# A change to a kernel

A Trainium2 kernel in raw Bass. Each change is traced through the code before it is run; then its result is given, and at the end why.

## The inputs

The reference program's inputs, by name, type and shape:

~~~text
x: float32 [2, 1024, 256]
cond_1024: float32 [2, 256]
L0_cond_weight: float32 [256, 256]
L0_ffn_W_in: float32 [256, 1024]
L0_ffn_b_in: float32 [1024]
L0_ffn_W_out: float32 [1024, 256]
L0_ffn_b_out: float32 [256]
L1_cond_W_f: float32 [256, 256]
L1_cond_b_f: float32 [256]
L1_cond_W_i: float32 [256, 256]
L1_cond_b_i: float32 [256]
L1_cond_W_h: float32 [256, 256]
L1_cond_b_h: float32 [256]
L1_ffn_gate_weight: float32 [8, 256]
L1_ffn_shared_gate_up: float32 [1876, 256]
L1_ffn_shared_down: float32 [256, 938]
L1_ffn_experts_gate_up: float32 [8, 1876, 256]
L1_ffn_experts_down: float32 [8, 256, 938]
~~~

## The kernel

This version passes the check below. Parts that the changes do not touch are left out, as marked.

~~~python
import concourse.bass as bass
from concourse import mybir
from contextlib import ExitStack
F32 = mybir.dt.float32
F16 = mybir.dt.float16
BF16 = mybir.dt.bfloat16
I32 = mybir.dt.int32
U32 = mybir.dt.uint32
ALU = mybir.AluOpType
ACT = mybir.ActivationFunctionType
AX = mybir.AxisListType
ABSMAX = bass.bass_isa.ReduceOp.absmax
P = 128
BATCH, SEQ, D = 2, 1024, 256
TOK = BATCH * SEQ
DC = D // P
FF = 1024
FC = FF // P
E = 8
TOPK = 2
I = 938
IC = -(-I // P)
HALF = I // 2
PAIRS = 2 * DC
DU = IC * D // PAIRS
PAIR = I + DU
SHIFT = PAIR
EW = PAIRS * PAIR
BANK = 512
BLK = 512
NB = TOK // BLK
PAIRS_H = NB * FC // 2
T = TOK // P
JT = TOPK * TOK // P + E
KT = T + JT
RING = 5
ROUTED = (T - 1) // RING
LAST = (KT - 1) // RING
assert 1 + ROUTED * RING == T and 1 + LAST * RING == KT
ROW = D + 4
INV, WGT, DST = D, D + 1, D + 2
SLOTS = (JT + 1) * P
OUTR = TOK + P
SHARED_SLOT = E - 1
ROUND = 1.5 * 2.0 ** 23
ROUND256 = ROUND * 256
EPS = 1e-8
TINY = 1e-30
TOP = 2.0 ** 14
TOP_SUM = 2.0 ** 15
UNITS = 2 * PAIRS
STEP_UNITS = {2: range(0, 3), 3: range(3, 6), 4: range(6, UNITS)}
BESIDE = {6: [(0, 0)], 7: [(0, 1)], 9: [(0, 2)], 10: [(0, 3)], 11: [(0, 4), (1, 0)], 12: [(1, 1)], 13: [(1, 2)],
          14: [(1, 3)], 15: [(1, 4)]}
FIRST_LATE = 2
SPLIT_TO = ROUTED + E - FIRST_LATE
SENDS = {9 + n: range(8 * n, 8 * n + 8) for n in range(4)}
TURN = (6, 7)
LOGITS, CHOOSE, PLACE = 6, 8, 9
LOGIT_BANKS = (2, 1)
def adaln_ffn_moe(nc, x_t, cond_t, cond_w, w_in_t, w_out, bias, rec_w, gate_w, experts, out):
    moved = nc.dram_tensor("moved_rows", (SLOTS, ROW), F32, kind="Internal").ap()
    ctx = ExitStack()
    with ctx:
        def sb(name, shape, dt=F32):
            return ctx.enter_context(nc.sbuf_tensor(name, shape, dt))
        def sem(name):
            return ctx.enter_context(nc.semaphore(name))
        W = sb("weight_slots", [P, SHIFT + E * EW])
        Wh = W[:].bitcast(F16)
        def chunks(ap, c):
            return ap.rearrange("p (c n) -> p c n", c=c)
        def raw(e):
            return e * EW + SHIFT
        NX = DC * TOK
# ... lines 76 to 83 left out
        wout = chunks(W[:, at:at + FC * D], FC)
# ... lines 85 to 92 left out
        def hid(b, f):
            g = raw(5) - FC * TOK + (b * FC + f) * BLK
            return W[:, g:g + BLK]
        def hid_pair(m):
            g = raw(5) - FC * TOK + 2 * m * BLK
            return W[:, g:g + 2 * BLK]
        def hid_halves(m):
            g = raw(5) - FC * TOK + 2 * (m - 2) * BLK
            return Wh[:, 2 * g:2 * g + 4 * BLK].rearrange("p (q h n) -> p q h n", q=2, h=2)
        assert raw(5) - FC * TOK - 4 * BLK >= raw(1) + 2 * FC * D
        def gsum(b, c):
            g = at + b * BLK // SEQ * (T // BATCH * ROW) + (b % (SEQ // BLK) * DC + c) * BLK
            return W[:, g:g + BLK]
# ... lines 106 to 109 left out
        rt = chunks(W[:, a5:a5 + 8 * P], 8)
        top = W[:, a5 + 8 * P:a5 + 9 * P].rearrange("p (t n) -> p t n", t=T)
# ... lines 112 to 122 left out
        bia = sb("bia", [P, 16])
# ... lines 124 to 129 left out
        before = sb("before", [P, P], BF16)
        ones = sb("ones", [P, P], BF16)
        notfirst = sb("notfirst", [P, E, T])
        wstat = sb("wstat", [P, 8, FC])
        amax = sb("amax", [P, 44])
        sc = sb("sc", [P, 8])
        wtop = sb("wtop", [P, 4])
# ... lines 137 to 155 left out
        wscale = sb("wscale", [P, 2])
# ... lines 157 to 173 left out
        ps = ctx.enter_context(nc.psum_tensor("ps", [P, 8 * BANK], F32))
        def bank(b, a=0, n=BANK):
            return ps[:, b * BANK + a:b * BANK + a + n]
        def unit_views(slot, n):
            a = slot * EW + (n // 2 * PAIR + n % 2 * I)
            w = (I, DU)[n % 2]
            return W[:, bass.ds(a + SHIFT, w)], Wh[:, bass.ds(a * 2, w)], Wh[:, bass.ds(a * 2 + w, w)]
        ld_cond = sem("ld_cond")
        ld_bias = sem("ld_bias")
        ld_small = sem("ld_small")
        ld_win = sem("ld_win")
        ld_wout = sem("ld_wout")
# ... lines 186 to 203 left out
        wstat_ready = sem("wstat_ready")
# ... lines 205 to 208 left out
        mm1_done = sem("mm1_done")
        gelu_done = sem("gelu_done")
# ... lines 211 to 217 left out
        wtop_part = sem("wtop_part")
# ... lines 219 to 236 left out
        rows_ready = sem("rows_ready")
        logits_done = sem("logits_done")
        logits_kept = sem("logits_kept")
        shifted = sem("shifted")
        exp_done = sem("exp_done")
        chosen_ready = sem("chosen_ready")
        rank_done = sem("rank_done")
        ranks_kept = sem("ranks_kept")
        route_ready = sem("route_ready")
        weight_set = sem("weight_set")
        sent = sem("sent")
        owner_ready = sem("owner_ready")
        max_step = sem("max_step")
# ... lines 250 to 254 left out
        high_done = sem("high_done")
        low_done = sem("low_done")
        split_done = sem("split_done")
        xT_raw = sem("xT_raw")
        xT_ready = sem("xT_ready")
# ... lines 260 to 262 left out
        silu_ready = sem("silu_ready")
# ... lines 264 to 275 left out
        added = sem("added")
# ... lines 277 to 283 left out
        def _(sp):
# ... lines 285 to 289 left out
            sp.dma_start(win_raw, w_in_t).then_inc(ld_win, 16)
            sp.dma_start(bia[:], bias).then_inc(ld_bias, 16)
            sp.dma_start(wout, w_out).then_inc(ld_wout, 16)
            sp.dma_start(W[:, raw(SHARED_SLOT):raw(SHARED_SLOT) + EW], experts[E]).then_inc(ld_shared, 16)
            sp.dma_start(recw, rec_w).then_inc(ld_small, 16)
# ... lines 295 to 298 left out
            def load_expert(e):
                sp.dma_start(W[:, raw(e):raw(e) + EW], experts[e]).then_inc(ld_exp[e], 16)
# ... lines 301 to 308 left out
            def load_x(j, u):
                sp.dma_start(xin[:, u, :], moved[bass.ds(j * P, P), :]).then_inc(xin_ready[u], 16)
            def load_late(e):
                if e > FIRST_LATE:
                    sp.wait_ge(ld_late, 16 * (e - FIRST_LATE))
                sp.dma_start(W[:, raw(e):raw(e) + EW], experts[e]).then_inc(ld_late, 16)
            sp.wait_ge(hid_ready, BATCH * DC)
# ... lines 316 to 319 left out
            for j in range(RING):
                load_x(j, j)
            sp.wait_ge(xT_ready, T)
            sp.wait_ge(meta_ready, T)
            load_late(4)
            sp.wait_ge(owner_ready, 1)
            for j in range(RING, 3 * RING):
                sp.wait_ge(xT_ready, T + j - RING + 1)
                sp.wait_ge(meta_ready, T + j - RING + 1)
                load_x(j, j % RING)
# ... lines 330 to 347 left out
        def _(pool):
            G = nc.gpsimd
# ... lines 350 to 392 left out
            pool.wait_ge(wtop_part, 1)
            G.partition_all_reduce(wtop[:, 1:2], wtop[:, 0:1], P, ABSMAX).then_inc(wtop_all, 1)
            def full_max(v):
                pool.wait_ge(wmax_part, v + 1)
                pool.sem_inc(max_turn, 1)
                G.partition_all_reduce(all_max[:], own_max[:], P, ABSMAX).then_inc(wmax_all, 1)
# ... lines 399 to 405 left out
            full_max(0)
            def shared_high(units):
                pool.wait_ge(wscale_ready, 1)
                for n in units:
                    src, hi, _ = unit_views(SHARED_SLOT, n)
                    pool.wait_ge(low_done, n + 1)
                    G.tensor_scalar(hi, src, wscale[:, n % 2:n % 2 + 1], 0.0, ALU.mult, ALU.add).then_inc(high_done, 1)
            for n in range(1, NB * DC + 1):
                b, c = divmod(n - 1, DC)
# ... lines 415 to 424 left out
            def add(i, u):
                G.tensor_copy(idx[:, u:u + 1].bitcast(I32), dst[:, bass.ds(i, 1)]).then_inc(idx_ready, 1)
                pool.wait_ge(y_ready, i + 1)
                pool.wait_ge(added, (i + 2) * 16)
                pool.wait_ge(idx_ready, i + 1)
                pool.sem_inc(add_turn, 1)
                G.indirect_dma_start(out, bass.IndirectOffsetOnAxis(ap=idx[:, u:u + 1], axis=0), yb[:, u, :],
                                     None, compute_op=ALU.add).then_inc(added, 16)
            for k in range(T):
                if k == 2:
# ... lines 435 to 445 left out
                for n in SENDS.get(k, ()):
# ... lines 447 to 451 left out
                    G.indirect_dma_start(moved, bass.IndirectOffsetOnAxis(ap=slot_of[:, choice, t:t + 1], axis=0),
                                         rows[:, t, :], None).then_inc(sent, 16)
            for steps, splits in (((ROUTED, SPLIT_TO), True), ((SPLIT_TO, LAST), False)):
                with pool.Fori(*steps) as q:
# ... lines 456 to 462 left out
        def _(act):
            A = nc.scalar.activation
# ... lines 465 to 479 left out
                    act.wait_ge(wint_done, 2 * c + half + 1)
                    A(win_q[:, c, half * BANK:(half + 1) * BANK], bank(2 * c + half), ACT.Copy).then_inc(win_ready, 1)
            act.wait_ge(gsc_ready, 1)
            for b in range(NB):
                t = slice(b * BLK, (b + 1) * BLK)
                A(x0[:, :, t], x0[:, :, t], ACT.Identity, bias=big[:, 0:1], scale=sc[:, 2:3]).then_inc(xround, 1)
            for g in range(NB * FC):
                b, f = divmod(g, FC)
                act.wait_ge(mm1_done, g + 1)
                A(hid(b, f), bank((g + 4) % 8), ACT.Gelu, bias=b_in[:, f:f + 1],
                  scale=gsc[:, f:f + 1]).then_inc(gelu_done, 1)
            act.wait_ge(hsc_ready, 1)
            for m in range(PAIRS_H + 2):
# ... lines 493 to 500 left out
            def gates(n):
                b, c = divmod(n, DC)
                t = slice(b * BLK, (b + 1) * BLK)
                act.wait_ge(rec_done, n + 1)
                a = 3 * (n % 2)
                A(fgate[:, c, t], bank(a), ACT.Sigmoid, bias=b_rec[:, 0, c:c + 1])
                A(igate[:, c, t], bank(a + 1), ACT.Sigmoid, bias=b_rec[:, 1, c:c + 1])
                A(cand[:, c, t], bank(a + 2), ACT.Identity, bias=b_rec[:, 2, c:c + 1]).then_inc(gates_done, 1)
# ... lines 509 to 515 left out
            def drain_rows(t0):
                for t in range(t0, t0 + 4):
                    act.wait_ge(rowt_done, t0 + 4)
                    if t >= 4:
                        act.wait_ge(rows_ready, t - 3)
                    A(hrow[:, t % 4, :], bank(t // 2 % 2, t % 2 * D, D), ACT.Copy).then_inc(rows_raw, 1)
            drain_rows(0)
            drain_rows(4)
            gate_ps = ps[:, 0:2 * BANK].rearrange("p (b n) -> p b n", b=2)[:, :, 0:HALF]
            def silu_of(k, first=False):
                act.wait_ge(g_done, k + 1)
                act.wait_ge(meta_ready, k + 1)
                if not first:
                    act.wait_ge(h_ready, k)
                A(silu, gate_ps, ACT.Silu, scale=gup_inv[:, bass.ds(k, 1)]).then_inc(silu_ready, 1)
            def sum_h(k):
                act.wait_ge(h_ready, k + 1)
                A(work[:, 0:I], h, ACT.Abs, accum_out=h_inv[:, 0:1]).then_inc(h_summed, 1)
            def drain_y(i, u):
                act.wait_ge(d_done, i + 1)
                act.wait_ge(yscale_ready, i + 1)
                A(yb[:, u, :], bank(6, 0, D), ACT.Copy, scale=y_scale[:, bass.ds(i, 1)]).then_inc(y_ready, 1)
            def drain_x(k):
                act.wait_ge(xT_raw, k + 1)
                A(xT[:].rearrange("p s c t -> p (s c t)"), bank(7, 0, D).bitcast(F16), ACT.Copy).then_inc(xT_ready, 1)
            def high_h(k):
                act.wait_ge(t_done, k + 1)
                A(h_T[:, 0].rearrange("p c t -> p (c t)"), ps[:, 4 * BANK:6 * BANK], ACT.Copy).then_inc(hT_high, 1)
            def norm_h(k):
                act.wait_ge(h_step, k * 2 + 2)
                A(hn[:, 0:I], h, ACT.Copy, scale=h_inv[:, 2:3]).then_inc(hn_ready, 1)
            def high_halves(e, units):
                v = e + 1
                act.wait_ge(wscale_ready, v + 1)
                for n in units:
                    src, hi, _ = unit_views(e, n)
                    act.wait_ge(low_done, v * UNITS + (n + 1))
                    A(hi, src, ACT.Copy, scale=wscale[:, n % 2:n % 2 + 1]).then_inc(high_done, 1)
            drain_x(0)
            for u in range(4):
                act.wait_ge(stored[u], 16 * T // 4)
            for k in range(T):
                silu_of(k, k == 0)
                if k in TURN:
                    drain_rows(T // 2 + 4 * TURN.index(k))
                drain_x(k + 1)
                sum_h(k)
                if k == CHOOSE:
                    act.wait_ge(shifted, 1)
                    A(rt[:, 1, :], rt[:, 0, :], ACT.Exp).then_inc(exp_done, 1)
                if k >= 2:
                    if k >= 2 + RING:
                        act.wait_ge(added, (k + 1 - RING) * 16 + 16)
                    drain_y(k - 2, (k - 2) % RING)
                if k >= 1:
                    high_h(k - 1)
                if k == 0:
                    act.wait_ge(consts, 11)
                norm_h(k)
                for e, step in BESIDE.get(k, ()):
                    if step >= 2:
                        high_halves(e, STEP_UNITS[step])
            for steps, splits in (((ROUTED, SPLIT_TO), True), ((SPLIT_TO, LAST), False)):
                with act.Fori(*steps) as q:
                    for u in range(RING):
                        k = q * RING + (u + 1)
                        silu_of(k)
                        drain_x(q * RING + (u + 2))
                        sum_h(k)
                        act.wait_ge(added, (q * RING + (u + 3 - RING)) * 16)
                        drain_y(q * RING + (u - 1), (u - 1) % RING)
                        high_h(q * RING + u)
                        norm_h(k)
                        if splits and u >= 2:
                            high_halves(q - (ROUTED - FIRST_LATE), STEP_UNITS[u])
            act.wait_ge(added, 16 * (KT - RING + 1))
            drain_y(KT - 2, (KT - 2) % RING)
            high_h(KT - 1)
            act.wait_ge(added, 16 * (KT - RING + 2))
            drain_y(KT - 1, (KT - 1) % RING)
        @block.vector
        def _(dve):
            steps = [0]
            def then(ins):
                steps[0] += 1
                ins.then_inc(dve_step, 1)
                dve.wait_ge(dve_step, steps[0])
            V = nc.vector
            dve.wait_ge(ld_cond, 32)
# ... lines 605 to 612 left out
            V.reciprocal(dinv[:], dinv[:]).then_inc(dinv_ready, 1)
            def weight_scale(w, a):
                then(V.tensor_reduce(wstat[:, a, :], w, AX.X, ALU.max, apply_absolute_value=True))
                then(V.tensor_scalar(wstat[:, a, :], wstat[:, a, :], EPS, None, ALU.max))
                then(V.reciprocal(wstat[:, a + 1, :], wstat[:, a, :]))
                V.tensor_scalar(wstat[:, a + 2, :], wstat[:, a + 1, :], 127.0, None, ALU.mult)
                return V.tensor_scalar(wstat[:, a + 3, :], wstat[:, a, :], 1.0 / 127.0, None, ALU.mult)
# ... lines 620 to 625 left out
            then(V.tensor_scalar(win_raw, win_raw, ROUND + 127.0, ROUND - 128.0, ALU.min, ALU.max))
            V.tensor_scalar(win_raw, win_raw, ROUND, None, ALU.subtract).then_inc(winq_ready, 1)
            n = 0
            for b in range(NB):
                for c in range(DC):
                    n += 1
                    dve.wait_ge(x0_ready, n)
                    ins = V.tensor_reduce(amax[:, n - 1:n], x0[:, c, b * BLK:(b + 1) * BLK], AX.X, ALU.max,
                                          apply_absolute_value=True)
                    if n == 2:
                        dve.wait_ge(ld_wout, 16)
                        weight_scale(wout, 4).then_inc(wstat_ready, 1)
                        dve.wait_ge(wstat_ready, 1)
                        V.tensor_reduce(wtop[:, 0:1], wstat[:, 7, :], AX.X, ALU.max).then_inc(wtop_part, 1)
            then(ins)
            V.tensor_reduce(amax[:, 8:9], amax[:, 0:8], AX.X, ALU.max).then_inc(xmax_part, 1)
            dve.wait_ge(xmax_all, 1)
            then(V.tensor_scalar(sc[:, 0:1], amax[:, 9:10], EPS, None, ALU.max))
            then(V.reciprocal(sc[:, 1:2], sc[:, 0:1]))
            V.tensor_scalar(sc[:, 2:3], sc[:, 1:2], 32767.0, None, ALU.mult)
            then(V.tensor_scalar(sc[:, 3:4], sc[:, 0:1], 1.0 / 32767.0, None, ALU.mult))
            V.tensor_scalar(gsc[:], wstat[:, 3, :], sc[:, 3:4], None, ALU.mult).then_inc(gsc_ready, 1)
            for b in range(NB):
                t = slice(b * BLK, (b + 1) * BLK)
# ... lines 650 to 653 left out
                V.scalar_tensor_tensor(xq[:, 1, :, t], x0[:, :, t], ROUND, xq[:, 0, :, t], ALU.subtract,
                                       ALU.subtract).then_inc(xq_ready, 1)
            def maxima(slot, half):
                pairs = W[:, bass.ds(raw(slot) + half * 2 * PAIR, 2 * PAIR)].rearrange("p (q n) -> p q n", q=2)
                V.tensor_reduce(part_max[:, 0, half:half + 1], pairs[:, :, 0:I], AX.XY, ALU.max,
                                apply_absolute_value=True)
                V.tensor_reduce(part_max[:, 1, half:half + 1], pairs[:, :, I:PAIR], AX.XY, ALU.max,
                                apply_absolute_value=True).then_inc(max_step, 1)
            def own_maximum(v):
                dve.wait_ge(max_step, v * 2 + 2)
                V.tensor_reduce(own_max[:], part_max[:], AX.X, ALU.max).then_inc(wmax_part, 1)
            def weight_scales(v):
                dve.wait_ge(wmax_all, v + 1)
                col = bass.ds(v, 1)
                V.tensor_scalar(winv[:, :, col], all_max[:].unsqueeze(2), TINY, 1.0 / TOP, ALU.max, ALU.mult)
                V.tensor_scalar(winv_now[:], all_max[:], TINY, 1.0 / TOP, ALU.max, ALU.mult).then_inc(winv_ready, 1)
                dve.wait_ge(winv_ready, v + 1)
                V.reciprocal(wscale[:], winv_now[:]).then_inc(wscale_ready, 1)
                dve.wait_ge(wscale_ready, v + 1)
            for n in range(NB * FC):
                b, f = divmod(n, FC)
                dve.wait_ge(gelu_done, n + 1)
                ins = V.tensor_reduce(amax[:, 10 + n:11 + n], hid(b, f), AX.X, ALU.max,
                                      apply_absolute_value=True)
            then(ins)
            V.tensor_reduce(amax[:, 42:43], amax[:, 10:42], AX.X, ALU.max).then_inc(hmax_part, 1)
            dve.wait_ge(hmax_all, 1)
            then(V.tensor_scalar(sc[:, 5:6], amax[:, 43:44], EPS, None, ALU.max))
            then(V.reciprocal(sc[:, 6:7], sc[:, 5:6]))
            V.tensor_scalar(sc[:, 7:8], sc[:, 5:6], 1.0 / 32767.0, None, ALU.mult)
            V.tensor_scalar(sc[:, 4:5], sc[:, 6:7], 32767.0, None, ALU.mult).then_inc(hsc_ready, 1)
            dve.wait_ge(hsc_ready, 1)
            dve.wait_ge(wtop_all, 1)
            V.tensor_scalar(wtop[:, 3:4], wtop[:, 1:2], 2.0, sc[:, 7:8], ALU.mult, ALU.mult)
            then(V.reciprocal(wtop[:, 2:3], wtop[:, 1:2]))
            V.tensor_scalar(wsf[:], wstat[:, 7, :], wtop[:, 2:3], 0.5, ALU.mult, ALU.mult).then_inc(wsf_ready, 1)
            def split_hidden(m):
                if m < PAIRS_H:
                    dve.wait_ge(hround, m + 1)
                    V.tensor_scalar(hid_pair(m), hid_pair(m), ROUND + 32767.0, ROUND - 32768.0, ALU.min, ALU.max)\
                        .then_inc(hclamp, 1)
                if m >= 2:
                    dve.wait_ge(hhigh, m - 1)
                    halves = hid_halves(m - 2)
                    V.tensor_tensor(halves[:, :, 1, :], hid_pair(m - 2).rearrange("p (q n) -> p q n", q=2),
                                    halves[:, :, 0, :], ALU.subtract).then_inc(hq_ready, 1)
            def drain_x1(b):
                dve.wait_ge(xb_ready, DC)
                for c in range(DC):
                    g = DC * b + c
                    t = slice(b * BLK, (b + 1) * BLK)
                    dve.wait_ge(mm2_done, g + 1)
                    V.scalar_tensor_tensor(x1[:, c, t], bank(g), wtop[:, 3:4], x1[:, c, t], ALU.mult, ALU.add)\
                        .then_inc(x1_ready, 1)
            def low_halves(slot, v, units):
                for n in units:
                    src, hi, lo = unit_views(slot, n)
                    dve.wait_ge(high_done, v * UNITS + (n + 1))
                    V.scalar_tensor_tensor(lo, src, wscale[:, n % 2:n % 2 + 1], hi, ALU.mult, ALU.subtract)\
                        .then_inc(low_done, 1)
                if n == UNITS - 1:
                    dve.wait_ge(low_done, v * UNITS + (UNITS + 2))
                    dve.sem_inc(split_done, 1)
            def weight_step(e, step):
                if step < 2:
                    maxima(e, step)
                    if step == 1:
                        own_maximum(e + 1)
                else:
                    low_halves(e, e + 1, STEP_UNITS[step])
            dve.sem_inc(low_done, 2)
            for m in range(PAIRS_H + 2):
                split_hidden(m)
                if m >= FC and m % (FC // 2) == 2:
                    drain_x1(m // (FC // 2) - 2)
            drain_x1(NB - 2)
# ... lines 730 to 734 left out
            def gate_sum(b, c):
                t = slice(b * BLK, (b + 1) * BLK)
                n = DC * b + c + 1
                dve.wait_ge(gates_done, n)
                then(V.scalar_tensor_tensor(gsum(b, c), fgate[:, c, t], EPS, igate[:, c, t], ALU.add, ALU.add))
                V.reciprocal(gsum(b, c), gsum(b, c)).then_inc(inv_ready, 1)
            def recur(bb, c):
                t = slice(bb * SEQ, (bb + 1) * SEQ)
                dve.wait_ge(decay_ready, DC * (bb + 1) * (SEQ // BLK))
                f = fgate[:, c, t]
                V.tensor_tensor_scan(hT[:, c, t], f, f, cond[:, c, bb:bb + 1], ALU.mult, ALU.bypass)
                dve.wait_ge(info_ready, DC * (bb + 1) * (SEQ // BLK))
                suffix = cand[:, c, t]
                then(V.tensor_tensor_scan(suffix[:, ::-1], f[:, ::-1], f[:, ::-1], 1.0, ALU.mult, ALU.bypass))
                i = igate[:, c, t]
                then(V.tensor_tensor(i, i, suffix, ALU.mult))
                then(V.tensor_tensor_scan(suffix, i, i, 0.0, ALU.add, ALU.bypass))
                V.tensor_tensor(hT[:, c, t], hT[:, c, t], suffix, ALU.add).then_inc(hid_ready, 1)
            def make_rows(t0):
                dve.wait_ge(rows_raw, t0 + 4)
                then(V.tensor_reduce(rstat[:, 0, :], hrow, AX.X, ALU.max, apply_absolute_value=True))
                then(V.tensor_scalar(rstat[:, 1, :], rstat[:, 0, :], TINY, 1.0 / TOP, ALU.max, ALU.mult))
                then(V.reciprocal(rstat[:, 2, :], rstat[:, 1, :]))
                r = rows[:, t0:t0 + 4, :]
                V.tensor_copy(r[:, :, INV:INV + 1], rstat[:, 1, :].unsqueeze(2))
                V.memset(r[:, :, ROW - 1:ROW], 0.0)
                V.tensor_copy(r[:, :, DST:DST + 1].bitcast(I32), rowid[:, t0:t0 + 4].unsqueeze(2))
                for q in range(4):
                    halves = r[:, q, 0:D].bitcast(F16)
                    ins = V.tensor_scalar(halves[:, 0:D], hrow[:, q, :], rstat[:, 2, q:q + 1], None, ALU.mult)
                then(ins)
                for q in range(4):
                    halves = r[:, q, 0:D].bitcast(F16)
                    V.scalar_tensor_tensor(halves[:, D:2 * D], hrow[:, q, :], rstat[:, 2, q:q + 1], halves[:, 0:D],
                                           ALU.mult, ALU.subtract).then_inc(rows_ready, 1)
            def keep_logits(half):
                dve.wait_ge(logits_done, half + 1)
                V.tensor_copy(rt[:, 7, half * P // 2:(half + 1) * P // 2], bank(LOGIT_BANKS[half], 0, P // 2)).then_inc(logits_kept, 1)
                dve.wait_ge(logits_kept, half + 1)
            def take_shared_meta(k):
                dve.wait_ge(rows_ready, k + 1)
                V.tensor_tensor(gup_inv[:, k:k + 1], rows[:, k, INV:INV + 1], winv[:, 0, 0:1], ALU.mult)
                V.tensor_copy(out_wgt[:, k:k + 1], winv[:, 1, 0:1])
                V.tensor_copy(dst[:, k:k + 1], rowid[:, k:k + 1]).then_inc(meta_ready, 1)
# ... lines 779 to 793 left out
            make_rows(4)
            def te(i):
                return rt[:, i, :].rearrange("p (t e) -> p t e", e=E)
            def per_tile(i):
                return r1[:, i, :].unsqueeze(2).to_broadcast([P, T, E])
            def choose():
                logits = te(7)
                then(V.tensor_reduce(r1[:, 0, :], logits, AX.X, ALU.max))
                V.tensor_tensor(te(0), logits, per_tile(0), ALU.subtract).then_inc(shifted, 1)
                dve.wait_ge(exp_done, 1)
                then(V.tensor_reduce(r1[:, 1, :], te(1), AX.X, ALU.add))
                then(V.reciprocal(r1[:, 2, :], r1[:, 1, :]))
                then(V.tensor_tensor(te(2), te(1), per_tile(2), ALU.mult))
                for t in range(T):
                    ins = V.max(top[:, t, :], te(2)[:, t, :])
                then(ins)
                for t in range(T):
                    ins = V.max_index(topi[:, t, :], top[:, t, :], te(2)[:, t, :])
                then(ins)
                V.tensor_copy(topf[:], topi[:, :, 0:TOPK].rearrange("p t k -> p k t"))
                then(V.tensor_tensor(r1[:, 3, :], top[:, :, 0], top[:, :, 1], ALU.add))
                then(V.tensor_scalar(r1[:, 3, :], r1[:, 3, :], EPS, None, ALU.add))
                then(V.reciprocal(r1[:, 4, :], r1[:, 3, :]))
                V.tensor_tensor(r1[:, 5, :], top[:, :, 1], r1[:, 4, :], ALU.mult)
                V.tensor_tensor(r1[:, 6, :], top[:, :, 0], r1[:, 4, :], ALU.mult)
                experts_row = iota_f[:, 0:E].unsqueeze(1).to_broadcast([P, T, E])
                for k in range(TOPK):
                    ins = V.tensor_tensor(te(3 + k), experts_row, topf[:, k, :].unsqueeze(2).to_broadcast([P, T, E]),
                                          ALU.is_equal)
                then(ins)
                V.tensor_tensor(chosen[:], te(3), te(4), ALU.add).then_inc(chosen_ready, 1)
            def keep_ranks():
                dve.wait_ge(rank_done, 1)
                V.tensor_copy(te(7), bank(0, 0, P).rearrange("p (t e) -> p t e", e=E))
                V.tensor_copy(rt[:, 5, :].rearrange("p (e t) -> p e t", e=E),
                              bank(0, P, P).rearrange("p (t e) -> p e t", e=E)).then_inc(ranks_kept, 1)
                dve.wait_ge(ranks_kept, 1)
            def place():
                et = rt[:, 5, :].rearrange("p (e t) -> p e t", e=E)
                then(V.tensor_tensor_scan(rt[:, 6, :], notfirst.rearrange("p e t -> p (e t)"), rt[:, 5, :], 0.0,
                                          ALU.mult, ALU.add))
                count = rt[:, 6, :].rearrange("p (e t) -> p e t", e=E)
                then(V.tensor_scalar(r8[:, 0, :], count[:, :, T - 1], 1.0 / P, 0.5 - 0.5 / P, ALU.mult, ALU.add))
                then(V.tensor_scalar(r8[:, 1, :], r8[:, 0, :], ROUND, ROUND, ALU.add, ALU.subtract))
                then(V.tensor_scalar(r8[:, 2, :], r8[:, 1, :], 1.0, None, ALU.max))
                then(V.tensor_tensor_scan(r8[:, 3, :], r8[:, 2, :], r8[:, 2, :], 0.0, ALU.add, ALU.bypass))
                then(V.tensor_tensor(r8[:, 4, :], r8[:, 3, :], r8[:, 2, :], ALU.subtract))
                then(V.tensor_scalar(r8[:, 5, :], r8[:, 4, :], float(P), None, ALU.mult))
                then(V.tensor_tensor(rt[:, 5, :], rt[:, 6, :], rt[:, 5, :], ALU.subtract))
                then(V.tensor_tensor(te(7), te(7), et.rearrange("p e t -> p t e"), ALU.add))
                then(V.tensor_tensor(te(7), te(7), r8[:, 5, :].unsqueeze(1).to_broadcast([P, T, E]), ALU.add))
                for k in range(TOPK):
                    then(V.tensor_tensor(te(3 + k), te(3 + k), te(7), ALU.mult))
                    then(V.tensor_reduce(topf[:, k, :], te(3 + k), AX.X, ALU.add))
                V.tensor_copy(slot_of[:], topf[:])
                V.tensor_copy(rows[:, :, WGT:WGT + 1], r1[:, 6, :].unsqueeze(2)).then_inc(route_ready, 1)
                then(V.tensor_tensor(owner_f, r8[0:1, 3, :].unsqueeze(1).to_broadcast([1, JT + 1, E]),
                                     iota_f[0:1, :].unsqueeze(2).to_broadcast([1, JT + 1, E]), ALU.is_le))
                then(V.tensor_reduce(owner_r[:], owner_f, AX.X, ALU.add))
                then(V.tensor_scalar(owner_r[:], owner_r[:], E - 1.0, None, ALU.min))
                V.tensor_scalar(tile_v[0:1, T:KT + 1], owner_r[:], 1.0, None, ALU.add)
                V.tensor_scalar(tile_at[0:1, T:KT + 1], owner_r[:], 2.0 * EW, None, ALU.mult).then_inc(owner_ready, 1)
            up_ps = ps[:, 2 * BANK:4 * BANK].rearrange("p (b n) -> p b n", b=2)[:, :, 0:HALF]
            def times_up(k, first=False):
                dve.wait_ge(u_done, k + 1)
                dve.wait_ge(silu_ready, k + 1)
                if not first:
                    dve.wait_ge(hn_ready, k)
                V.tensor_tensor(h.rearrange("p (b n) -> p b n", b=2), silu, up_ps, ALU.mult).then_inc(h_ready, 1)
            def h_scales(k):
                dve.wait_ge(h_summed, k + 1)
                V.tensor_scalar(h_inv[:, 1:2], h_inv[:, 0:1], TINY, 1.0 / TOP_SUM, ALU.max, ALU.mult)\
                    .then_inc(h_step, 1)
                dve.wait_ge(h_step, k * 2 + 1)
                V.reciprocal(h_inv[:, 2:3], h_inv[:, 1:2]).then_inc(h_step, 1)
                one = bass.ds(k, 1)
                V.scalar_tensor_tensor(y_scale[:, one], h_inv[:, 1:2], gup_inv[:, one], out_wgt[:, one], ALU.mult,
                                       ALU.mult).then_inc(yscale_ready, 1)
            def take_meta(k, u, loaded, v):
                dve.wait_ge(*loaded)
                one = bass.ds(k, 1)
                V.tensor_tensor(gup_inv[:, one], xin[:, u, INV:INV + 1], winv[:, 0, bass.ds(v, 1)], ALU.mult)
                V.tensor_tensor(out_wgt[:, one], xin[:, u, WGT:WGT + 1], winv[:, 1, bass.ds(v, 1)], ALU.mult)
                V.tensor_copy(dst[:, one], xin[:, u, DST:DST + 1].bitcast(I32)).then_inc(meta_ready, 1)
            def low_h(k):
                dve.wait_ge(hT_high, k + 1)
                V.tensor_tensor(h_T[:, 1].rearrange("p c t -> p (c t)"), ps[:, 4 * BANK:6 * BANK],
                                h_T[:, 0].rearrange("p c t -> p (c t)"), ALU.subtract).then_inc(hT_low, 1)
            def scales_of(k):
                return dve.value_load(tile_v[0:1, bass.ds(k, 1)], min_val=0, max_val=E)
            for k in range(T):
# ... lines 885 to 891 left out
                if k < 4:
                    gate_sum(2 + k // 2, k % 2)
                elif k < 6:
                    recur(1, k - 4)
                if k in TURN:
                    make_rows(T // 2 + 4 * TURN.index(k))
                if k == CHOOSE:
                    choose()
                beside = BESIDE.get(k, ())
                for e, step in beside:
                    if step < 2:
                        if step == 0:
                            dve.wait_ge(ld_exp[e], 16)
                        weight_step(e, step)
                    if step == 2:
                        weight_scales(e + 1)
                h_scales(k)
                if k >= 1:
                    low_h(k - 1)
                if k == PLACE:
                    keep_ranks()
                    place()
                for e, step in beside:
                    if step >= 2:
                        weight_step(e, step)
            for steps_, splits in (((ROUTED, SPLIT_TO), True), ((SPLIT_TO, LAST), False)):
                with dve.Fori(*steps_) as q:
                    for u in range(RING):
# ... lines 920 to 925 left out
                        if splits and u < 2:
                            if u == 0:
                                dve.wait_ge(ld_late, (q - (ROUTED - 1)) * 16)
                            weight_step(e, u)
                        if splits and u == 2:
                            weight_scales(q + (FIRST_LATE - ROUTED + 1))
                        h_scales(k)
                        low_h(q * RING + u)
                        if splits and u >= 2:
                            weight_step(e, u)
            low_h(KT - 1)
        @block.tensor
        def _(pe):
            M = nc.tensor.matmul
            pe.wait_ge(condw_ready, BATCH * DC)
            n = 0
# ... lines 942 to 994 left out
            def turn_rows(t0):
                for t in range(t0, t0 + 4):
                    for c in range(DC):
                        ins = nc.tensor.transpose(bank(t // 2 % 2, (t % 2 * DC + c) * P, P),
                                                  hT[:, c, t * P:(t + 1) * P], ident[:])
                    ins.then_inc(rowt_done, 1)
            pe.wait_ge(ld_small, 16 * 2)
            for n in range(NB * DC):
                b, o = divmod(n, DC)
                a = 3 * (n % 2)
                pe.wait_ge(x1_ready, max(DC * (b + 1), a + 3))
                if n >= 2:
                    pe.wait_ge(gates_done, n - 1)
# ... lines 1008 to 1019 left out
            def logits(half):
                for t in range(half * T // 2, (half + 1) * T // 2):
                    for c in range(DC):
                        ins = M(bank(LOGIT_BANKS[half], t % (T // 2) * E, E), hT[:, c, t * P:(t + 1) * P], gatew[:, c, :],
                                start=(c == 0), stop=(c == DC - 1))
                ins.then_inc(logits_done, 1)
# ... lines 1026 to 1031 left out
            def turn_x(row, loaded):
                pe.wait_ge(*loaded)
                halves = row[:, 0:D].bitcast(F16)
                to = bank(7, 0, D).bitcast(F16)
                for q in range(2 * DC):
                    ins = nc.tensor.transpose(to[:, q * P:(q + 1) * P], halves[:, q * P:(q + 1) * P], ident_h[:])
                ins.then_inc(xT_raw, 1)
            def product(which, at):
                for c in range(DC):
                    a = 2 * PAIR * (2 * c + which)
                    for part, low in ((0, 0), (0, 1), (1, 0)):
                        for b in range(2):
                            ins = M(bank(2 * which + b, 0, HALF), xT[:, part, c, :],
                                    Wh[:, bass.ds(at + (a + low * I + b * HALF), HALF)],
                                    start=(c == 0 and part == 0 and low == 0), stop=(c == DC - 1 and part == 1))
                return ins
            def gate(k, at, first=False):
                pe.wait_ge(xT_ready, k + 1)
                if not first:
                    pe.wait_ge(silu_ready, k)
                product(0, at).then_inc(g_done, 1)
            def up(k, at, first=False):
                if not first:
                    pe.wait_ge(h_ready, k)
                product(1, at).then_inc(u_done, 1)
            def down(i, at, first=False):
                pe.wait_ge(hT_low, i + 1)
                if not first:
                    pe.wait_ge(y_ready, i)
                for c in range(IC):
                    a = 2 * (c // 2 * PAIR + I) + c % 2 * D
                    for part, low in ((0, 0), (0, 1), (1, 0)):
                        ins = M(bank(6, 0, D), h_T[:, part, c, :], Wh[:, bass.ds(at + (a + low * DU), D)],
                                start=(c == 0 and part == 0 and low == 0), stop=(c == IC - 1 and part == 1))
                ins.then_inc(d_done, 1)
            def turn_h(i, first=False):
                pe.wait_ge(hn_ready, i + 1)
                if not first:
                    pe.wait_ge(hT_low, i)
                for c in range(IC):
                    ins = nc.tensor.transpose(bank(4, c * P, P), hn[:, c * P:(c + 1) * P], ident[:])
                ins.then_inc(t_done, 1)
            def owner_of(k):
                return pe.value_load(tile_v[0:1, bass.ds(k, 1)], min_val=0, max_val=E)
            def place_of(k):
                return pe.value_load(tile_at[0:1, bass.ds(k, 1)], min_val=0, max_val=2 * SHARED_SLOT * EW)
# ... lines 1078 to 1082 left out
            pe.wait_ge(logits_kept, 1)
            for k in range(T):
                if k - 1 in TURN:
                    pe.wait_ge(rows_raw, T // 2 + 4 * (TURN.index(k - 1) + 1))
                if k - 1 == LOGITS:
                    pe.wait_ge(logits_kept, 2)
                if k - 1 == PLACE:
                    pe.wait_ge(ranks_kept, 1)
                gate(k, shared, k == 0)
                up(k, shared, k == 0)
                if k in TURN:
                    pe.wait_ge(silu_ready, k + 1)
                    pe.wait_ge(hid_ready, BATCH * DC)
                    turn_rows(T // 2 + 4 * TURN.index(k))
                if k == LOGITS:
                    pe.wait_ge(rows_raw, 12)
                    logits(1)
                if k + 1 < T:
                    turn_x(rows[:, k + 1, :], (rows_ready, k + 2))
                else:
                    turn_x(xin[:, 0, :], (xin_ready[0], 16))
                if k >= 2:
                    down(k - 2, shared, k == 2)
                if k >= 1:
                    turn_h(k - 1, k == 1)
                if k == PLACE:
                    pe.wait_ge(silu_ready, k + 1)
                    pe.wait_ge(chosen_ready, 1)
                    flat = chosen[:].rearrange("p t e -> p (t e)")
                    M(bank(0, 0, P), before[:], flat, start=True, stop=True)
                    M(bank(0, P, P), ones[:], flat, start=True, stop=True).then_inc(rank_done, 1)
            pe.wait_ge(owner_ready, 1)
            with pe.Fori(ROUTED, LAST) as q:
                for u in range(RING):
                    k = q * RING + (u + 1)
                    if u == 0:
                        v, at = owner_of(k), {0: place_of(k)}
# ... lines 1120 to 1133 left out
def kernel(**inputs):
# ... lines 1135 to 1137 left out
    def part(a, c):
        return np.ascontiguousarray(a.reshape(c, P, -1).transpose(1, 0, 2))
    n = {k: np.asarray(v) for k, v in inputs.items()}
    def expert(gate_up, down):
        gu = part(gate_up.T, DC).reshape(P, PAIRS, I)
        dn = part(np.pad(down.T, ((0, IC * P - I), (0, 0))), IC).reshape(P, PAIRS, DU)
        return np.concatenate([gu, dn], 2).reshape(P, EW)
# ... lines 1145 to 1160 left out
    args = [nc.dram_tensor(f"in_{k}", a.shape, F32, kind="ExternalInput").ap() for k, a in arrays.items()]
    out = nc.dram_tensor("out_rows", (OUTR, D), F32, kind="ExternalOutput").ap()
# ... lines 1163 to 1166 left out
~~~

## The check

Each version is built for the chip and then run in the instruction-level simulator with its race detector on. The run must end, and the outputs must be finite and agree with the reference within bounds. A version can fail by a data race, a semaphore race, a deadlock, NaN or inf, wrong values, a read of memory that it has not written, or a refusal by the build. The simulator fills memory that was never written with NaN and refuses most reads of bytes that still belong to an earlier tile. The race detector takes semaphore waits and drains, with what follows from them, as order. Queue order serves between TensorE's matmuls and transposes, except in the row-tile case below; on another engine it does not order a compute instruction's write after an earlier compute instruction's read, whatever the distance. It also counts as data races, when nothing orders them, two engines on one PSUM bank and 32-partition quadrant, reads included; two matmuls from different row tiles of one tiling mode into one bank and quadrant; and two Pool instructions in which different Q7 cores both read or both write the same 16 partitions, the cores being counted from each operand's start partition. A wait on an engine's compute instruction covers its earlier compute instructions. Most reads of SBUF or PSUM bytes last written under another tensor's name are refused, padding included.

## Change 1, to the kernel above

~~~diff
--- before.py
+++ after.py
@@ -50,13 +50,13 @@
 TOP_SUM = 2.0 ** 15
 UNITS = 2 * PAIRS
 STEP_UNITS = {2: range(0, 3), 3: range(3, 6), 4: range(6, UNITS)}
-BESIDE = {6: [(0, 0)], 7: [(0, 1)], 9: [(0, 2)], 10: [(0, 3)], 11: [(0, 4), (1, 0)], 12: [(1, 1)], 13: [(1, 2)],
-          14: [(1, 3)], 15: [(1, 4)]}
+BESIDE = {1: [(0, 0)], 3: [(0, 1)], 8: [(0, 2)], 10: [(0, 3), (1, 0)], 11: [(0, 4), (1, 1)], 12: [(1, 2)],
+          13: [(1, 3)], 14: [(1, 4)]}
 FIRST_LATE = 2
 SPLIT_TO = ROUTED + E - FIRST_LATE
 SENDS = {9 + n: range(8 * n, 8 * n + 8) for n in range(4)}
 TURN = (6, 7)
-LOGITS, CHOOSE, PLACE = 6, 8, 9
+LOGITS, CHOOSE, WEIGH, PLACE = 6, 7, 8, 9
 LOGIT_BANKS = (2, 1)
 def adaln_ffn_moe(nc, x_t, cond_t, cond_w, w_in_t, w_out, bias, rec_w, gate_w, experts, out):
     moved = nc.dram_tensor("moved_rows", (SLOTS, ROW), F32, kind="Internal").ap()
@@ -240,6 +240,7 @@
         shifted = sem("shifted")
         exp_done = sem("exp_done")
         chosen_ready = sem("chosen_ready")
+        top_ready = sem("top_ready")
         rank_done = sem("rank_done")
         ranks_kept = sem("ranks_kept")
         route_ready = sem("route_ready")
@@ -575,19 +576,16 @@
                 for e, step in BESIDE.get(k, ()):
                     if step >= 2:
                         high_halves(e, STEP_UNITS[step])
-            for steps, splits in (((ROUTED, SPLIT_TO), True), ((SPLIT_TO, LAST), False)):
-                with act.Fori(*steps) as q:
-                    for u in range(RING):
-                        k = q * RING + (u + 1)
-                        silu_of(k)
-                        drain_x(q * RING + (u + 2))
-                        sum_h(k)
-                        act.wait_ge(added, (q * RING + (u + 3 - RING)) * 16)
-                        drain_y(q * RING + (u - 1), (u - 1) % RING)
-                        high_h(q * RING + u)
-                        norm_h(k)
-                        if splits and u >= 2:
-                            high_halves(q - (ROUTED - FIRST_LATE), STEP_UNITS[u])
+            with act.Fori(ROUTED, LAST) as q:
+                for u in range(RING):
+                    k = q * RING + (u + 1)
+                    silu_of(k)
+                    drain_x(q * RING + (u + 2))
+                    sum_h(k)
+                    act.wait_ge(added, (q * RING + (u + 3 - RING)) * 16)
+                    drain_y(q * RING + (u - 1), (u - 1) % RING)
+                    high_h(q * RING + u)
+                    norm_h(k)
             act.wait_ge(added, 16 * (KT - RING + 1))
             drain_y(KT - 2, (KT - 2) % RING)
             high_h(KT - 1)
@@ -632,11 +630,6 @@
                     dve.wait_ge(x0_ready, n)
                     ins = V.tensor_reduce(amax[:, n - 1:n], x0[:, c, b * BLK:(b + 1) * BLK], AX.X, ALU.max,
                                           apply_absolute_value=True)
-                    if n == 2:
-                        dve.wait_ge(ld_wout, 16)
-                        weight_scale(wout, 4).then_inc(wstat_ready, 1)
-                        dve.wait_ge(wstat_ready, 1)
-                        V.tensor_reduce(wtop[:, 0:1], wstat[:, 7, :], AX.X, ALU.max).then_inc(wtop_part, 1)
             then(ins)
             V.tensor_reduce(amax[:, 8:9], amax[:, 0:8], AX.X, ALU.max).then_inc(xmax_part, 1)
             dve.wait_ge(xmax_all, 1)
@@ -670,6 +663,10 @@
                 dve.wait_ge(winv_ready, v + 1)
                 V.reciprocal(wscale[:], winv_now[:]).then_inc(wscale_ready, 1)
                 dve.wait_ge(wscale_ready, v + 1)
+            dve.wait_ge(ld_wout, 16)
+            weight_scale(wout, 4).then_inc(wstat_ready, 1)
+            dve.wait_ge(wstat_ready, 1)
+            V.tensor_reduce(wtop[:, 0:1], wstat[:, 7, :], AX.X, ALU.max).then_inc(wtop_part, 1)
             for n in range(NB * FC):
                 b, f = divmod(n, FC)
                 dve.wait_ge(gelu_done, n + 1)
@@ -705,22 +702,25 @@
                     dve.wait_ge(mm2_done, g + 1)
                     V.scalar_tensor_tensor(x1[:, c, t], bank(g), wtop[:, 3:4], x1[:, c, t], ALU.mult, ALU.add)\
                         .then_inc(x1_ready, 1)
-            def low_halves(slot, v, units):
+            def low_halves(slot, v, units, high=False):
                 for n in units:
                     src, hi, lo = unit_views(slot, n)
+                    if high:
+                        dve.wait_ge(low_done, v * UNITS + (n + 1))
+                        V.tensor_scalar(hi, src, wscale[:, n % 2:n % 2 + 1], None, ALU.mult).then_inc(high_done, 1)
                     dve.wait_ge(high_done, v * UNITS + (n + 1))
                     V.scalar_tensor_tensor(lo, src, wscale[:, n % 2:n % 2 + 1], hi, ALU.mult, ALU.subtract)\
                         .then_inc(low_done, 1)
                 if n == UNITS - 1:
                     dve.wait_ge(low_done, v * UNITS + (UNITS + 2))
                     dve.sem_inc(split_done, 1)
-            def weight_step(e, step):
+            def weight_step(e, step, high=False):
                 if step < 2:
                     maxima(e, step)
                     if step == 1:
                         own_maximum(e + 1)
                 else:
-                    low_halves(e, e + 1, STEP_UNITS[step])
+                    low_halves(e, e + 1, STEP_UNITS[step], high)
             dve.sem_inc(low_done, 2)
             for m in range(PAIRS_H + 2):
                 split_hidden(m)
@@ -805,8 +805,9 @@
                 then(V.reciprocal(r1[:, 2, :], r1[:, 1, :]))
                 then(V.tensor_tensor(te(2), te(1), per_tile(2), ALU.mult))
                 for t in range(T):
-                    ins = V.max(top[:, t, :], te(2)[:, t, :])
-                then(ins)
+                    V.max(top[:, t, :], te(2)[:, t, :]).then_inc(top_ready, 1)
+            def weigh():
+                dve.wait_ge(top_ready, T)
                 for t in range(T):
                     ins = V.max_index(topi[:, t, :], top[:, t, :], te(2)[:, t, :])
                 then(ins)
@@ -824,9 +825,9 @@
                 V.tensor_tensor(chosen[:], te(3), te(4), ALU.add).then_inc(chosen_ready, 1)
             def keep_ranks():
                 dve.wait_ge(rank_done, 1)
-                V.tensor_copy(te(7), bank(0, 0, P).rearrange("p (t e) -> p t e", e=E))
+                V.tensor_copy(te(7), bank(7, D, P).rearrange("p (t e) -> p t e", e=E))
                 V.tensor_copy(rt[:, 5, :].rearrange("p (e t) -> p e t", e=E),
-                              bank(0, P, P).rearrange("p (t e) -> p e t", e=E)).then_inc(ranks_kept, 1)
+                              bank(7, D + P, P).rearrange("p (t e) -> p e t", e=E)).then_inc(ranks_kept, 1)
                 dve.wait_ge(ranks_kept, 1)
             def place():
                 et = rt[:, 5, :].rearrange("p (e t) -> p e t", e=E)
@@ -895,8 +896,6 @@
                     recur(1, k - 4)
                 if k in TURN:
                     make_rows(T // 2 + 4 * TURN.index(k))
-                if k == CHOOSE:
-                    choose()
                 beside = BESIDE.get(k, ())
                 for e, step in beside:
                     if step < 2:
@@ -908,6 +907,10 @@
                 h_scales(k)
                 if k >= 1:
                     low_h(k - 1)
+                if k == CHOOSE:
+                    choose()
+                if k == WEIGH:
+                    weigh()
                 if k == PLACE:
                     keep_ranks()
                     place()
@@ -932,7 +935,7 @@
                         h_scales(k)
                         low_h(q * RING + u)
                         if splits and u >= 2:
-                            weight_step(e, u)
+                            weight_step(e, u, high=True)
             low_h(KT - 1)
         @block.tensor
         def _(pe):
@@ -1086,8 +1089,6 @@
                     pe.wait_ge(rows_raw, T // 2 + 4 * (TURN.index(k - 1) + 1))
                 if k - 1 == LOGITS:
                     pe.wait_ge(logits_kept, 2)
-                if k - 1 == PLACE:
-                    pe.wait_ge(ranks_kept, 1)
                 gate(k, shared, k == 0)
                 up(k, shared, k == 0)
                 if k in TURN:
@@ -1097,6 +1098,8 @@
                 if k == LOGITS:
                     pe.wait_ge(rows_raw, 12)
                     logits(1)
+                if k - 1 == PLACE:
+                    pe.wait_ge(ranks_kept, 1)
                 if k + 1 < T:
                     turn_x(rows[:, k + 1, :], (rows_ready, k + 2))
                 else:
@@ -1106,11 +1109,11 @@
                 if k >= 1:
                     turn_h(k - 1, k == 1)
                 if k == PLACE:
-                    pe.wait_ge(silu_ready, k + 1)
+                    pe.wait_ge(xT_ready, k + 2)
                     pe.wait_ge(chosen_ready, 1)
                     flat = chosen[:].rearrange("p t e -> p (t e)")
-                    M(bank(0, 0, P), before[:], flat, start=True, stop=True)
-                    M(bank(0, P, P), ones[:], flat, start=True, stop=True).then_inc(rank_done, 1)
+                    M(bank(7, D, P), before[:], flat, start=True, stop=True)
+                    M(bank(7, D + P, P), ones[:], flat, start=True, stop=True).then_inc(rank_done, 1)
             pe.wait_ge(owner_ready, 1)
             with pe.Fori(ROUTED, LAST) as q:
                 for u in range(RING):
~~~

### Trace

1. Hunks in order.
- BESIDE is remapped: (0,0) at k=1, (0,1) at 3, (0,2) at 8, (0,3) and (1,0) at 10, (0,4) and (1,1) at 11, then (1,2), (1,3), (1,4) at 12 to 14. CHOOSE goes from 8 to 7, and WEIGH=8 is new.
- A new semaphore `top_ready`.
- ACT's two ring loops become one `Fori(ROUTED, LAST)` without `high_halves`.
- DVE's `weight_scale(wout, 4)` moves from n == 2 of the x0 loop to just before the gelu maxima (`wstat`, `wtop`, `wstat_ready`, `wtop_part`).
- `low_halves` and `weight_step` gain `high`, with a DVE `tensor_scalar` into `hi` that increments `high_done`.
- `choose` is cut after `V.max`, and the rest becomes `weigh`.
- The ranks move from bank 0 to bank 7, columns 256 to 511.
- In DVE's token loop `choose()` moves from before the weight steps to after `h_scales(k)` and `low_h(k - 1)`; `weigh()` follows it.
- The ring's DVE weight steps pass `high=True`.
- PE's wait on `ranks_kept` moves from before `gate` to before `turn_x`; the rank matmuls wait for `xT_ready` k+2 in place of `silu_ready`.

2. BESIDE. Constants: DU = 8*256/4 = 512, PAIR = 1450, EW = 5800, UNITS = 8. Expert 0's maxima now start at k=1 and wait for `ld_exp[0]`. Its `load_expert` call stands in left-out lines, so the wait it sits behind cannot be settled here. `weight_scales(1)` runs at k=8 on `wmax_all` 2. `weight_scales(2)` runs at k=12, after `own_maximum(2)` at k=11, a distance of one trip, as 12 to 13 was before. The pool lines that call `full_max` in the loop are left out.

3. Weight order on the new map. Does slot 1's split start before slot 0's has ended? Slot 1's unit 0 writes words from 5800, where slot 0's last raw pair lies (1450 + 3*1450 = 5800). Units of (0,4) end at k=11 with `dve.wait_ge(low_done, v * UNITS + (UNITS + 2))`, v=1, so 18. (1,2) starts at k=12, and ACT's unit 0 waits for 2*8+1 = 17, which with the initial 2 means 15 low units: 8 of the shared slot and 7 of slot 0. Words 5800 to 6737 are the source of unit 6, the seventh. The line closes this.

4. `wout` scale. `gsc` reads `wstat[:, 3, :]`, which is the w_in group, so it does not depend on the moved call. `wsf` reads `wstat[:, 7, :]` long after. Pool waits for `wtop_part` before `full_max(0)`. Whether pool serves `xmax_all` before that wait is in left-out lines; if it came later, DVE's `dve.wait_ge(xmax_all, 1)` would now stop it. Not decidable from print.

5. `high=True`. ACT no longer increments `high_done` in the ring, and DVE adds one per unit. For v and n, DVE waits for `low_done` v*8+n+1, so low units up to n-2 are done. It writes `hi` at words a and up, the bytes of unit n-2's source, already read. It then waits for `high_done` v*8+n+1, which its own instruction meets. The pointer scalar fits `tensor_scalar`: fp32 source, fp16 output, both in SBUF. `wscale` is rewritten only in `weight_scales`, after the step-4 wait on `low_done`. The counts agree.

6. Merged ACT loop. Two ranges joined at SPLIT_TO cover the same q. The body keeps silu, drain_x, sum_h, drain_y, high_h, norm_h. Nothing waits for the lost ACT splits but DVE's `high_done` wait, met in step 5.

7. `top_ready`. Sixteen `V.max` each add 1, and `dve.wait_ge(top_ready, T)` asks for 16. No other increment is printed. The read of `top` in `max_index` is covered.

8. Ranks in bank 7. `turn_x` writes columns 0 to 255 of that bank and ACT's `drain_x` reads them. At k=9 PE waits for `xT_ready` 11; `drain_x(0)` gives 1 and `drain_x(k + 1)` gives k+2 = 11, so ACT has finished with turn_x(10)'s result. The matmuls each have start and stop, so no partial sum is open; the Trainium skill's PSUM page says `first_mm` clears bits and not data. DVE reads after `rank_done`. PE's next use is turn_x(11) at k=10, after `pe.wait_ge(ranks_kept, 1)`. ACT's drain_x(11) waits for `xT_raw` 12, behind that. No two engines meet on the bank. Gate(10) needs no rank wait, since bank 0 holds no ranks now.

9. Is the logits half kept before `choose` at k=7? PE's gate(7) stands behind `pe.wait_ge(logits_kept, 2)`, and `h_scales(7)` depends on it through up(7), `h_ready` and `sum_h(7)`. So if k=7 reaches `h_scales`, both halves are in `te(7)`.

10. The place of `choose()`. DVE at k=7 now issues `h_scales(7)`, then `low_h(6)`, then `choose()`. `low_h(6)` opens with `dve.wait_ge(hT_high, k + 1)`, so `hT_high` 7. Who gives the seventh? Only `high_h`: `...ACT.Copy).then_inc(hT_high, 1)`, and `high_h(k - 1)` runs once per trip from k=1. Trips 1 to 6 give 6 (high_h(0) to high_h(5)). The seventh is high_h(6), in ACT's trip 7.

11. ACT's trip 7 in order: `silu_of(7)`, `drain_rows(12)`, `drain_x(8)`, `sum_h(7)`, then
`if k == CHOOSE:` / `act.wait_ge(shifted, 1)` / Exp,
then `drain_y(5)`, then `high_h(6)`. CHOOSE is 7, so ACT stands at `shifted` before high_h(6). `shifted` is incremented only in `choose()`: `V.tensor_tensor(te(0), logits, per_tile(0), ALU.subtract).then_inc(shifted, 1)`.

12. Can another engine break this? DVE waits for `hT_high` 7 with `choose` behind it. ACT waits for `shifted` 1 with high_h(6) behind it. Each queue takes its waits in program order. PE's turn_h(6) gives `t_done` 7, which ACT needs too but which does not release `shifted`. Before the change, `choose()` ran ahead of `h_scales(k)` and `low_h(k - 1)`, so `shifted` arrived first; the ACT block was left where it was. The cycle is closed on every schedule.

13. `weigh()` at k=8 also follows `low_h(7)`, but ACT waits for nothing from `weigh`, and PE needs `chosen_ready` only at k=9. That placement is sound.

14. Weighing. The loop through `shifted` and `hT_high` at k=7 is certain. The unseen points of steps 2 and 4, the expert 0 load wait and the pool order, would if bad stop the run earlier in the same manner. The bank 7 move, the split of `choose` and the DVE high halves hold as printed. Forecast: a deadlock, with DVE in `low_h(6)` and ACT in front of the Exp.

Verdict before the run: it deadlocks (chance of passing: 3 in 100).

### Result

The version failed with a data race.

~~~text
RaceCondition: Single-core race (core 0)
READ(bia) without proper synchronization with prior op WRITE(bia) that updates ld_bias to 16, but this READ only waited on ld_bias >= 0. The prior op is SDMA packets on HWDGE queue of SP (qSPDynamicHW) engines 0,1,2,3,4,5,6,7,8,9,10,11,12,13,14,15 (#7 on engine 0).
Prior Instruction I-59 :  SP DMACopy out=[dt.float32@bia_set:[[16, 128], [1, 16]]] in=[dt.float32@in_bias_set:[[16, 128], [1, 16]]] queue=qSPDynamicHW mode=Copy oob_is_err=True cce_op=AluOpType.bypass single_packet=False ant_dge_precooked=True  update:S[ld_bias]+=16
Current Instruction I-903 : ACT Activation wait:S[mm1_done]>=1 out=[dt.float32@weight_slots_set+14066:[[47850, 128], [1, 512]]] in=[dt.float32@ps_set+2048:[[4096, 128], [1, 512]], dt.float32@bia_set:[[16, 128], [1, 1]], dt.float32@gsc_set:[[8, 128], [1, 1]], 0] func=ActivationFunctionType.Gelu  update:S[gelu_done]++1
~~~

## Trying a fix

The message: the first Gelu, after `mm1_done` 1, reads `bia` while no wait covers the load that raises `ld_bias` to 16. SP issues `bia` after `win_raw` and before `wout`. Formerly DVE waited for `ld_wout` 16 at `n == 2`, before `gsc_ready`; the completion increments also follow the earlier `bia` writes on those engines, so ACT's `gsc_ready` wait covered them. Moving the `weight_scale(wout, 4)` block below `gsc_ready` cut that chain. A repair needs ACT's own `ld_bias` wait, which keeps the move and likely serves the `b_rec` reads too. Steps 10 to 12's cycle also remains: DVE's `low_h(6)` needs `hT_high` 7 from `high_h(6)`, queued behind Exp's wait for `shifted`. Exp has to follow `high_h` and `norm_h` on ACT.

~~~diff
--- before.py
+++ after.py
@@ -482,4 +482,5 @@
                     A(win_q[:, c, half * BANK:(half + 1) * BANK], bank(2 * c + half), ACT.Copy).then_inc(win_ready, 1)
             act.wait_ge(gsc_ready, 1)
+            act.wait_ge(ld_bias, 16)
             for b in range(NB):
                 t = slice(b * BLK, (b + 1) * BLK)
@@ -562,7 +563,4 @@
                 drain_x(k + 1)
                 sum_h(k)
-                if k == CHOOSE:
-                    act.wait_ge(shifted, 1)
-                    A(rt[:, 1, :], rt[:, 0, :], ACT.Exp).then_inc(exp_done, 1)
                 if k >= 2:
                     if k >= 2 + RING:
@@ -574,4 +572,7 @@
                     act.wait_ge(consts, 11)
                 norm_h(k)
+                if k == CHOOSE:
+                    act.wait_ge(shifted, 1)
+                    A(rt[:, 1, :], rt[:, 0, :], ACT.Exp).then_inc(exp_done, 1)
                 for e, step in BESIDE.get(k, ()):
                     if step >= 2:
~~~

SP issues the bias load once, so `ld_bias` 16 is reachable and covers every later ACT read. At k=7 `high_h(6)` and `norm_h(7)` need nothing from `choose()`; `h_scales(7)` precedes it, and DVE then gives `shifted`. Reaching Gelu also shows that Pool serves `xmax_all` before its `wtop_part` wait. The remaining risk is the left-out place of `load_expert(0)`, now needed at k=1, and hidden reuse of weight words; otherwise the counts agree. Chance of passing: 77 in 100.

The patched version passed the check.

The pass confirms the cure with both hunks in place: each order is supplied by a wait or by program order, and the check is not merely quieted. Neither hunk was run alone, and the patched version was not run on a chip. The bias wait stands a little early, ahead of the x0 rounding; `Exp` now queues behind `drain_y(5)`, `high_h(6)` and `norm_h(7)`. Two demands of the try are stricter than the faults require. A DVE wait for `ld_bias` 16 ahead of `gsc_ready` would order the Gelu reads as well, so the wait need not be ACT's own. To break the cycle `Exp` need only follow `high_h(6)`, since nothing in front of `choose()` at k=7 waits for `norm_h(7)`. What the try says of `b_rec` and of `load_expert(0)` rests on left-out lines.

## Why change 1 failed

By the DMA page of the Trainium skill, a load's full completion count, and no smaller one, shows that its data has landed, and each increment lands after the earlier writes of its SDMA engine. The later `wout` load therefore lent its order to the bias, if it too ran on all 16 engines (likely at 128 partitions). The hazard is real on a chip, though the small load would probably be there in time.

For the second fault: two in-order queues stop when each waits for what the other has queued behind its own wait. Before the change `choose()` ran ahead of `low_h(k - 1)`, which kept them apart.

The trace in hindsight. Step 4 went wrong. For `gsc` it checked data only: "`gsc` reads `wstat[:, 3, :]`, which is the w_in group, so it does not depend on the moved call". It took a wait to protect only the buffer that it names. SP's printed order, the lack of any printed `ld_bias` wait and `act.wait_ge(gsc_ready, 1)` would have pointed to the lost cover, though left-out lines could have held another wait. Its pool worry comes to nothing: the Gelu was reached, and the patched version passes with the moved call.

The cycle of steps 10 to 12 stands by the printed lines, but the run stopped earlier, so the hang itself was not seen. The patched version moves the Exp and ends. Step 2's open point, expert 0's load at k=1, is settled too: the patched version keeps that map and passes. Step 14 forecast the deadlock and, for an earlier stop, named only the unseen points of steps 2 and 4; the bias race was neither.

To carry over. When a change removes a wait on a DMA, or moves it past a semaphore increment or a use, list that DMA and the earlier DMAs on its engines. Check, for each consumer behind that increment or use, whether the wait was its only order after them.
